# A change to a kernel

A Trainium2 kernel in Tile for eight cores. Each change is traced through the code before it is run; then its result is given, and at the end why.

## The inputs

From the reference program:

~~~python
kernel_name = 'mk_decoder_preln_d1_seqx_r4_27b6a4'
~~~

The reference program's inputs, by name, type and shape, before any split over the cores:

~~~text
x: bfloat16 [64, 128, 256]
ctx_1024: bfloat16 [64, 128, 256]
fside_Bx1xSxS2_0: bfloat16 [64, 1, 128, 128]
L0_attn_Wq: bfloat16 [256, 256]
L0_attn_bq: bfloat16 [256]
L0_attn_Wk: bfloat16 [256, 256]
L0_attn_bk: bfloat16 [256]
L0_attn_Wv: bfloat16 [256, 256]
L0_attn_bv: bfloat16 [256]
L0_attn_Wo: bfloat16 [256, 256]
L0_attn_bo: bfloat16 [256]
L0_xattn_Wq: bfloat16 [1024, 256]
L0_xattn_Wk: bfloat16 [1024, 256]
L0_xattn_Wv: bfloat16 [1024, 256]
L0_xattn_Wo: bfloat16 [256, 1024]
L0_ffn_w1: bfloat16 [1024, 256]
L0_ffn_b1: bfloat16 [1024]
L0_ffn_w2: bfloat16 [256, 1024]
L0_ffn_b2: bfloat16 [256]
~~~

## The kernel

This version passes the check below. Parts that the changes do not touch are left out, as marked.

~~~python
import numpy as np
from concourse import bass, mybir
from concourse.libnrt import PhysicalAddress
from concourse.replica_groups import get_dma_mask_from_physical, logical_to_physical_core_id
dt = mybir.dt
AF = mybir.ActivationFunctionType
ALU = mybir.AluOpType
AX = mybir.AxisListType
BF, F32, F16 = dt.bfloat16, dt.float32, dt.float16
B = 8
MAGIC = 1536.0
CORES = ("core_a", "core_b", "hbm")
def input_shard_spec():
    return {
        "x": (CORES, None, None),
        "ctx_1024": (CORES, None, None),
        "fside_Bx1xSxS2_0": (CORES, None, None, None),
    }
class View:
    def __init__(self, tile, arr, p0, p1, chain):
        self.tile, self.arr, self.p0, self.p1, self.chain = tile, arr, p0, p1, chain
    @property
    def shape(self):
        return (self.p1 - self.p0,) + self.arr.shape[1:]
    def __getitem__(self, idx):
        t = idx if isinstance(idx, tuple) else (idx,)
        a, b, _ = t[0].indices(self.p1 - self.p0)
        return View(self.tile, self.arr[(slice(None),) + t[1:]], self.p0 + a, self.p0 + b, self.chain + [("__getitem__", (idx,), {})])
    def rearrange(self, pattern, **sizes):
        lhs, rhs = [_groups(s) for s in pattern.split("->")]
        known = dict(sizes)
        for g, n in zip(lhs, self.arr.shape):
            rest = 1
            for x in g:
                rest *= known.get(x, 1)
            for x in g:
                if x not in known:
                    known[x] = n // rest
        shape = []
        for g in rhs:
            n = 1
            for x in g:
                n *= known[x]
            shape.append(n)
        return View(self.tile, self.arr.reshape(shape), self.p0, self.p1, self.chain + [("rearrange", (pattern,), sizes)])
    def unsqueeze(self, i):
        return View(self.tile, np.expand_dims(self.arr, i), self.p0, self.p1, self.chain + [("unsqueeze", (i,), {})])
    def to_broadcast(self, shape):
        return View(self.tile, np.broadcast_to(self.arr, (1,) + tuple(shape[1:])), self.p0, self.p1, self.chain + [("to_broadcast", (shape,), {})])
    def real(self):
        r = self.tile.get()
        for m, a, k in self.chain:
            r = getattr(r, m)(*a, **k)
        return r
    def region(self):
        u = np.unique(self.arr)
        return (self.p0, self.p1, int(u[0]), int(u[-1]), u)
# ... lines 58 to 70 left out
def _overlap(a, b):
    if a[0] >= b[1] or b[0] >= a[1] or a[2] > b[3] or b[2] > a[3]:
        return False
    if len(a[4]) == a[3] - a[2] + 1 and len(b[4]) == b[3] - b[2] + 1:
        return True
    return bool(np.intersect1d(a[4], b[4], assume_unique=True).size)
class Lazy:
    def __init__(self, make, shape, dtype, key=None, slots=0, psum=False):
        self.make, self.shape, self.dtype, self.key, self.slots, self.psum = make, list(shape), dtype, key, slots, psum
        self.obj = None
        self.acc = []
        self.left = 0
        self.done = 0
    def get(self):
        if self.obj is None:
            self.obj = self.make()
        return self.obj
    def full(self):
        n = 1
        for x in self.shape[1:]:
            n *= x
        return View(self, np.arange(n).reshape([1] + self.shape[1:]), 0, self.shape[0], [])
    def __getitem__(self, idx):
        return self.full()[idx]
class Pool_:
    def __init__(self, rec, pool, bufs, psum=False, lazy=True):
        self.rec, self.pool, self.bufs, self.psum, self.lazy = rec, pool, bufs, psum, lazy
    def tile(self, shape, dtype, name, tag=None, bufs=None):
        kw = {"name": name}
        if tag:
            kw["tag"] = tag
        if bufs:
            kw["bufs"] = bufs
        make = lambda: self.pool.tile(shape, dtype, **kw)
        if not self.lazy:
            t = Lazy(make, shape, dtype, psum=self.psum)
            t.get()
            return t
        return Lazy(make, shape, dtype, (id(self), tag or name), bufs or self.bufs, self.psum)
def _res(x):
    if isinstance(x, View):
        return x.real()
    if isinstance(x, Lazy):
        return x.get()
    return x
LAT = {"PE": 240.0, "ACT": 190.0, "DVE": 145.0, "POOL": 130.0, "DMA": 0.0}
PATIENCE = 300.0
class Recorder:
    def __init__(self):
        self.on = False
        self.ops = []
        self.prio = 0.0
        self.event = 0
    def engine(self, name, real):
        rec = self
        class E:
            def __getattr__(self, meth):
                def call(*a, **k):
                    if rec.on:
                        return rec.add(name, real, meth, a, k)
                    return getattr(real, meth)(*[_res(x) for x in a], **{q: _res(x) for q, x in k.items()})
                return call
        return E()
    def arrives(self, view, t):
        self.ops.append(dict(eng="DMA", calls=[], reads=[], writes=[view], dur=t, prio=-1e9, ev=-1))
    def add(self, eng, real, meth, a, k):
        writes, reads = [], []
        names = ["out"] if "out" in k else []
# ... lines 139 to 149 left out
        if eng == "PE" and last and last["eng"] == "PE" and last["ev"] == self.event and last["writes"][0].tile is writes[0].tile:
# ... lines 151 to 160 left out
    def either(self, *alts):
        if not self.on:
            return getattr(alts[0][1], alts[0][2])(**{q: _res(x) for q, x in alts[0][3].items()})
        o = None
        for eng, real, meth, k in alts:
            self.add(eng, real, meth, (), k)
            p = self.ops.pop()
            if o is None:
                o = dict(p, eng=None, alts={})
            o["alts"][eng] = (p["dur"], p["calls"])
        self.ops.append(o)
    @staticmethod
    def mode(k):
        l = k.get("lhsT")
        return l is not None and l.shape[0] == 64
    def cost(self, eng, meth, a, k, writes, reads):
# ... lines 177 to 181 left out
        ps = any(r.tile.psum for r in reads)
# ... lines 183 to 193 left out
        if eng == "DVE":
# ... lines 195 to 203 left out
            elif sb and meth in ("tensor_scalar", "tensor_copy"):
                r *= 4 if small else 2
            elif sb and meth == "tensor_tensor" and small:
                r *= 2
            return 65 + n / r + 59 * ptr
        if meth == "tensor_scalar":
            return 175 + (1.47 if ptr > 1 else 1.1) * n
        if k.get("op") == ALU.pow:
            return 330
        return 110 + 2.15 * n
    def schedule(self, free0, win):
        ops = self.ops
        deps = [set() for _ in ops]
        tiles = set()
        for i, o in enumerate(ops):
            seen = {}
            for v, wr in [(v, False) for v in o["reads"]] + [(v, True) for v in o["writes"]]:
                if not isinstance(v, View):
                    continue
                t = v.tile
                reg = v.region()
                for j, jw, jreg in t.acc:
                    if (wr or jw) and j != i and _overlap(reg, jreg):
                        deps[i].add(j)
                seen.setdefault(id(t), (t, []))[1].append((i, wr, reg))
            for t, l in seen.values():
                t.acc += l
                t.left += 1
                tiles.add(t)
        n = len(ops)
        users = [[] for _ in ops]
        cnt = [len(d) for d in deps]
        for i, d in enumerate(deps):
            for j in d:
                users[j].append(i)
        otiles = []
        for o in ops:
            s = {}
            for v in o["reads"] + o["writes"]:
                if isinstance(v, View) and v.tile.key is not None:
                    s[id(v.tile)] = v.tile
            otiles.append(list(s.values()))
# ... lines 246 to 251 left out
        def offer(i):
            for e in ops[i].get("alts") or [ops[i]["eng"]]:
                avail[e].append(i)
# ... lines 255 to 257 left out
        def finish(i, s):
# ... lines 259 to 261 left out
            for u in users[i]:
                same = ops[u]["eng"] == o["eng"]
                lat = LAT[o["eng"]] if not same or o["eng"] in ("DVE", "ACT") else 0.0
                if same and o["eng"] == "PE" and not any(isinstance(v, View) and v.tile.psum and v.tile in [w.tile for w in o["writes"]] for v in ops[u]["reads"]):
                    lat = 0.0
                ready[u] = max(ready[u], e + lat)
                cnt[u] -= 1
                if cnt[u] == 0:
                    offer(u)
            for t in otiles[i]:
                t.left -= 1
                t.done = max(t.done, e + LAT[o["eng"]])
                if t.left == 0:
                    slots[t.key].append(t.done)
# ... lines 276 to 279 left out
        while left:
            best = None
            for e in free:
                cand = []
                for i in avail[e]:
                    s = max(free[e], ready[i])
                    ok = True
                    for t in otiles[i]:
                        if id(t) not in held:
                            fl = slots.setdefault(t.key, [0.0] * t.slots)
                            if not fl:
                                ok = False
                                break
                            s = max(s, min(fl))
                    if ok and "alts" in ops[i]:
                        first = next(iter(ops[i]["alts"]))
                        if e != first and max(free[first], ready[i]) <= s + PATIENCE:
                            continue
                    if ok:
# ... lines 299 to 311 left out
            for t in otiles[i]:
                if id(t) not in held:
                    held.add(id(t))
                    fl = slots[t.key]
                    fl.remove(min(fl))
            free[e] = finish(i, s)
            left -= 1
        order = sorted((i for i in range(n) if ops[i]["calls"]), key=lambda i: (start[i], i))
        self.end = max(free.values())
        return order, start
    def emit(self, order):
        for i in order:
            for real, meth, a, k in self.ops[i]["calls"]:
                getattr(real, meth)(*[_res(x) for x in a], **{q: _res(x) for q, x in k.items()})
def kernel(tc, ins, outs):
    nc = tc.nc
    rec = Recorder()
    V, S, P, T = rec.engine("DVE", nc.vector), rec.engine("ACT", nc.scalar), rec.engine("POOL", nc.gpsimd), rec.engine("PE", nc.tensor)
    SY = rec.engine("SP", nc.sync)
    out = outs[0]
    pools = []
    def pool(name, bufs, space=None):
        cm = tc.tile_pool(name=name, bufs=bufs, **({"space": space} if space else {}))
        p = cm.__enter__()
        pools.append(cm)
        return p
    rconst = pool("const", 1)
    const = Pool_(rec, rconst, 1, lazy=False)
    wk = Pool_(rec, pool("wk", 3), 3)
    st = Pool_(rec, pool("st", 6), 6)
    big = Pool_(rec, pool("big", 2, bass.MemoryType.PSUM), 2, psum=True)
    sm = Pool_(rec, pool("sm", 4, bass.MemoryType.PSUM), 4, psum=True)
    mid_cm = tc.tile_pool(name="mid", bufs=1)
    mid = Pool_(rec, mid_cm.__enter__(), 1, lazy=False)
    def load(name, shape, ap, eng=SY, dtype=BF):
        t = (const if shape[0] == 1 or shape[1] * (shape[2] if len(shape) > 2 else 1) < 64 else mid).tile(shape, dtype, name=name)
        eng.dma_start(out=t[:], in_=ap)
        return t
    x_sb = mid.tile([128, B, 256], BF, name="x_sb")
# ... lines 351 to 355 left out
    def load_t(name, shape, ap, pl=mid):
        t = pl.tile(shape, BF, name=name)
        SY.dma_start_transpose(out=t[:], in_=ap[:, :])
        return t
# ... lines 360 to 365 left out
    W = {}
# ... lines 367 to 373 left out
    W["oT"] = load_t("xWoT", [128, 8, 256], ins["L0_xattn_Wo"])
    w1T = load_t("w1T", [128, 2, 1024], ins["L0_ffn_w1"], const)
    w2T = load_t("w2T", [128, 8, 256], ins["L0_ffn_w2"], const)
    W["w1T"] = w1T
    b1 = load("b1", [128, 8], col("L0_ffn_b1"))
    b2 = load("b2", [1, 256], row("L0_ffn_b2"))
    S.preload_act_table_set("natural_log_exp_and_others")
    def make_ident(name, dtype):
        t = const.tile([128, 128], dtype, name=name)
        P.memset(t[:], 1.0)
        P.affine_select(out=t[:], in_=t[:], pattern=[[-1, 128]], compare_op=ALU.is_equal, fill=0.0, base=0, channel_multiplier=1)
        return t
    ident = make_ident("ident", BF)
    ident16 = make_ident("ident16", F16)
    ident32 = make_ident("ident32", F32)
    cmask = const.tile([128, 128], F32, name="cmask")
    P.memset(cmask[:], 0.0)
    P.affine_select(out=cmask[:], in_=cmask[:], pattern=[[-1, 128]], compare_op=ALU.is_ge, fill=-1e30, base=0, channel_multiplier=1)
    ones1 = const.tile([1, 128], BF, name="ones1")
    V.memset(ones1[:], 1.0)
    ones1f = const.tile([1, 128], F32, name="ones1f")
    V.memset(ones1f[:], 1.0)
    nc3 = const.tile([128, 3], F32, name="nc3")
    V.memset(nc3[:, 0:2], -1.0)
    V.memset(nc3[:, 2:3], -0.25)
    magic = const.tile([128, 1], F32, name="magic")
    V.memset(magic[:], MAGIC)
    mhalf = const.tile([128, 1], F32, name="mhalf")
    V.memset(mhalf[:], -0.5)
    eps = const.tile([128, 1], F32, name="eps")
    V.memset(eps[:], 1e-5)
    def xcopy(dst, src):
        rec.either(("ACT", nc.scalar, "copy", dict(out=dst, in_=src)), ("DVE", nc.vector, "tensor_copy", dict(out=dst, in_=src)))
    def transposes(dst, blocks, idn, dtype, evac):
        n = len(blocks)
        ps = sm.tile([128, 1024], dtype, name="tp", tag="sm")
        for i, blk in enumerate(blocks):
            T.transpose(ps[:, i * 128:(i + 1) * 128], blk, idn[:])
        src = ps[:, 0:n * 128]
        if len(dst.shape) == 3:
            src = src.rearrange("p (n f) -> p n f", n=n)
        xcopy(dst, src)
    def ln_stats(mv, src):
        s6 = st.tile([128, 6], F32, name="s6")
        V.bn_stats(out=s6[:], in_=src)
        V.bn_aggr(out=mv, in_=s6[:])
    def rstd(dst, var):
        S.activation(dst, var, AF.Ln, bias=eps[:, 0:1])
        S.activation(dst, dst, AF.Exp, scale=-0.5)
    def rstd_p(dst, var):
        P.tensor_scalar(out=dst, in0=var, scalar1=1e-5, scalar2=1.0, op0=ALU.add, op1=ALU.mult)
        P.tensor_tensor(out=dst, in0=dst, in1=mhalf[:, 0:1], op=ALU.pow)
    def nbias(dst, mean, rs, eng=P):
        if eng is V:
            V.scalar_tensor_tensor(out=dst, in0=mean, scalar=-1.0, in1=rs, op0=ALU.mult, op1=ALU.mult)
        else:
            P.tensor_scalar(out=dst, in0=mean, scalar1=rs, scalar2=-1.0, op0=ALU.mult, op1=ALU.mult)
    def ln_apply(dst, src, rs, nbv, eng=P):
        k = dict(out=dst, in0=src, scalar1=rs, scalar2=nbv, op0=ALU.mult, op1=ALU.add)
        if eng is None:
            rec.either(("POOL", nc.gpsimd, "tensor_scalar", k), ("DVE", nc.vector, "tensor_scalar", k))
        else:
            eng.tensor_scalar(**k)
    mv1 = const.tile([128, B, 2], F32, name="mv1")
    rs1 = const.tile([128, B], F32, name="rs1")
    nb1 = const.tile([128, B], F32, name="nb1")
    xn = mid.tile([128, B, 256], BF, name="xn")
    xnT = mid.tile([128, 2, B * 128], BF, name="xnT")
    def ln1(lo, hi):
        hs = slice(lo, hi)
        for b in range(lo, hi):
            ln_stats(mv1[:, b, :], x_sb[:, b, :])
        rstd(rs1[:, hs], mv1[:, hs, 1])
        nbias(nb1[:, hs], mv1[:, hs, 0], rs1[:, hs], V)
        for b in range(lo, hi):
            ln_apply(xn[:, b, :], x_sb[:, b, :], rs1[:, b:b + 1], nb1[:, b:b + 1], V if b < 2 else None)
    def ln1_t(lo, hi):
        n = hi - lo
        ps = sm.tile([128, 2, n * 128], BF, name="tp", tag="sm")
        for k in range(2):
            for i in range(n):
                T.transpose(ps[:, k, i * 128:(i + 1) * 128], xn[:, lo + i, k * 128:(k + 1) * 128], ident[:])
        xcopy(xnT[:, :, lo * 128:hi * 128], ps[:])
    G = mid.tile([128, 2, 256], BF, name="G")
    Wvo = mid.tile([128, 2, 256], BF, name="Wvo")
    u_sb = const.tile([128, 2], F32, name="u_sb")
    v_sb = const.tile([128, 2], BF, name="v_sb")
    c_sb = const.tile([1, 1], BF, name="c_sb")
    bvo = const.tile([1, 256], BF, name="bvo")
    bvo_b = mid.tile([128, 256], F32, name="bvo_b")
    b2_b = const.tile([128, 256], F32, name="b2_b")
    xb = mid.tile([128, B, 256], F32, name="xb")
    def fold(dst, lt, rt):
        ps = sm.tile([128, 512], F32, name="gp", tag="sm")
        for m in range(2):
            for j in range(2):
                T.matmul(ps[:, m * 256:(m + 1) * 256], lhsT=lt[:, j, m * 128:(m + 1) * 128], rhs=rt[:, j, :], start=(j == 0), stop=(j == 1))
        xcopy(dst[:].rearrange("p a b -> p (a b)"), ps[:])
    def fold_qk():
        fold(G, WqT, WkT)
        ps = sm.tile([128, 512], F32, name="up", tag="sm")
# ... lines 475 to 482 left out
        S.copy(out=u_sb[:], in_=ps[:, 0:2])
        S.copy(out=v_sb[:], in_=ps[:, 2:4])
        S.copy(out=c_sb[:], in_=ps[0:1, 4:5])
    def fold_vo():
        fold(Wvo, WvT, Wo)
        ps = sm.tile([128, 512], F32, name="up", tag="sm")
        for j in range(2):
            T.matmul(ps[0:1, 256:512], lhsT=bv[:, j:j + 1], rhs=Wo[:, j, :], start=(j == 0), stop=(j == 1))
        V.tensor_tensor(out=bvo[:], in0=ps[0:1, 256:512], in1=bo[:], op=ALU.add)
        bps = sm.tile([128, 512], F32, name="bvo_ps", tag="sm")
        T.matmul(bps[:, 0:256], lhsT=ones1[:], rhs=bvo[:], start=True, stop=True)
        S.copy(out=bvo_b[:], in_=bps[:, 0:256])
    def mk_b2():
        bps = sm.tile([128, 512], F32, name="b2_ps", tag="sm")
        T.matmul(bps[:, 0:256], lhsT=ones1[:], rhs=b2[:], start=True, stop=True)
        xcopy(b2_b[:], bps[:, 0:256])
    def mk_xb(b):
        P.tensor_tensor(out=xb[:, b, :], in0=x_sb[:, b, :], in1=bvo_b[:], op=ALU.add)
    rr = const.tile([128, B], F32, name="rr")
    TT = mid.tile([128, 2, B * 128], BF, name="TT")
    Vp = mid.tile([128, B, 256], BF, name="Vp")
    def proj(lo, hi):
        n = (hi - lo) * 128
        for m in range(2):
            ps = sm.tile([128, 512], F32, name="Tp", tag="sm")
            for j in range(2):
                T.matmul(ps[:, 0:n], lhsT=G[:, j, m * 128:(m + 1) * 128], rhs=xnT[:, j, lo * 128:hi * 128], start=(j == 0), stop=(j == 1))
            rec.either(("ACT", nc.scalar, "activation", dict(out=TT[:, m, lo * 128:hi * 128], in_=ps[:, 0:n], func=AF.Identity, bias=u_sb[:, m:m + 1])),
                       ("DVE", nc.vector, "tensor_scalar", dict(out=TT[:, m, lo * 128:hi * 128], in0=ps[:, 0:n], scalar1=u_sb[:, m:m + 1], scalar2=None, op0=ALU.add)))
        rrp = sm.tile([128, 512], F32, name="rrp", tag="sm")
        for i in range(hi - lo):
            b = lo + i
            for j in range(2):
                T.matmul(rrp[:, i:i + 1], lhsT=xnT[:, j, b * 128:(b + 1) * 128], rhs=v_sb[:, j:j + 1], start=(j == 0), stop=False)
            T.matmul(rrp[:, i:i + 1], lhsT=ones1[:], rhs=c_sb[:], start=False, stop=True)
        S.activation(rr[:, lo:hi], rrp[:, 0:hi - lo], AF.Copy, scale=1.0 / 16.0)
    def projv(b2):
        ps = sm.tile([128, 512], F32, name="Vpp", tag="sm")
        for bb in range(2):
            b = b2 * 2 + bb
            for j in range(2):
                T.matmul(ps[:, bb * 256:(bb + 1) * 256], lhsT=xnT[:, j, b * 128:(b + 1) * 128], rhs=Wvo[:, j, :], start=(j == 0), stop=(j == 1))
        xcopy(Vp[:, b2 * 2:b2 * 2 + 2, :].rearrange("p a b -> p (a b)"), ps[:])
    Vx = mid.tile([128, B, 16, 65], BF, name="Vx")
    P.memset(Vx[:, :, :, 64:65], 1.0)
    kTs, qTs, x2Ts = {}, {}, {}
    def kpart(b, h):
        if h == 0:
            kTs[b] = wk.tile([128, 8, 128], BF, name="kT", bufs=6)
        ps = sm.tile([128, 512], F32, name="kp", tag="sm")
        for e in range(4):
            ee = 4 * h + e
            for j in range(2):
                T.matmul(ps[:, e * 128:(e + 1) * 128], lhsT=W["kT"][:, j, ee * 128:(ee + 1) * 128], rhs=ctxT[:, j, b * 128:(b + 1) * 128], start=(j == 0), stop=(j == 1))
        xcopy(kTs[b][:, 4 * h:4 * h + 4, :].rearrange("p a b -> p (a b)"), ps[:])
    def vpart(b, h):
        ps = sm.tile([128, 512], F32, name="vp", tag="sm")
        for j in range(2):
            T.matmul(ps[:], lhsT=ctxT[:, j, b * 128:(b + 1) * 128], rhs=W["vT"][:, j, h * 512:(h + 1) * 512], start=(j == 0), stop=(j == 1))
        xcopy(Vx[:, b, 8 * h:8 * h + 8, 0:64], ps[:].rearrange("p (h d) -> p h d", h=8))
    def qpart(b, h):
        if h == 0:
            qTs[b] = wk.tile([128, 8, 128], BF, name="qT")
        ps = sm.tile([128, 512], F32, name="qp", tag="sm")
        for e in range(4):
            ee = 4 * h + e
            for j in range(2):
                T.matmul(ps[:, e * 128:(e + 1) * 128], lhsT=W["qT"][:, j, ee * 128:(ee + 1) * 128], rhs=x2Ts[b][:, j, :], start=(j == 0), stop=(j == 1))
        xcopy(qTs[b][:, 4 * h:4 * h + 4, :].rearrange("p a b -> p (a b)"), ps[:])
    x1 = mid.tile([128, B, 256], F32, name="x1")
    x2 = const.tile([128, B, 256], F32, name="x2")
    xn3T = const.tile([128, 2, B * 128], F16, name="xn3T")
    amax = const.tile([128, B], F32, name="amax")
    def self_steps(b):
        bs = slice(b * 128, (b + 1) * 128)
        ps = sm.tile([128, 512], F32, name="rawp", tag="sm")
        for j in range(2):
            T.matmul(ps[:, 0:128], lhsT=TT[:, j, bs], rhs=xnT[:, j, bs], start=(j == 0), stop=(j == 1))
        raw = wk.tile([128, 128], F32, name="raw")
        rec.either(("ACT", nc.scalar, "activation", dict(out=raw[:], in_=ps[:, 0:128], func=AF.Identity, bias=rr[:, b:b + 1], scale=1.0 / 16.0)),
                   ("DVE", nc.vector, "tensor_scalar", dict(out=raw[:], in0=ps[:, 0:128], scalar1=1.0 / 16.0, scalar2=rr[:, b:b + 1], op0=ALU.mult, op1=ALU.add)))
        yield
        nm = st.tile([128, 3], F32, name="nm")
        wsc = wk.tile([128, 128], F32, name="wsc")
        V.tensor_tensor_reduce(out=wsc[:], in0=raw[:], in1=cmask[:], op0=ALU.add, op1=ALU.max, scale=1.0, scalar=-1e30, accum_out=nm[:, 0:1])
        c64 = wk.tile([128, 64], F32, name="c64")
        crs = wk.tile([128, 32], F32, name="crs")
        r4 = raw[:].rearrange("p (a c) -> p a c", c=4)
        c2 = c64[:].rearrange("p (a c) -> p a c", c=2)
        P.tensor_tensor(out=c2, in0=r4[:, :, 0:2], in1=r4[:, :, 2:4], op=ALU.add)
        P.tensor_tensor(out=crs[:], in0=c2[:, :, 0], in1=c2[:, :, 1], op=ALU.add)
        yield
        m8 = wk.tile([128, 64], F32, name="m8")
        work = wk.tile([128, 128], F32, name="work")
        cur = raw
        for it in range(8):
            V.max(out=m8[:, it * 8:(it + 1) * 8], in_=cur[:])
            if it < 7:
                V.match_replace(out=work[:], in_to_replace=m8[:, it * 8:(it + 1) * 8], in_values=cur[:], imm_value=-1e30)
                cur = work
            yield
        V.tensor_reduce(out=nm[:, 2:3], in_=crs[:], axis=AX.X, op=ALU.max)
        P.tensor_scalar(out=nm[:, 1:2], in0=m8[:, 0:1], scalar1=0.0, scalar2=1.0, op0=ALU.max, op1=ALU.mult)
        sp = wk.tile([128, 128], F32, name="sp")
        V.scalar_tensor_tensor(out=sp[:], in0=raw[:], scalar=m8[:, 63:64], in1=raw[:], op0=ALU.is_ge, op1=ALU.mult)
        nb = st.tile([128, 3], F32, name="nb")
        P.tensor_tensor(out=nb[:], in0=nm[:], in1=nc3[:], op=ALU.mult)
        yield
        z = st.tile([128, 3], F32, name="z")
        pw = wk.tile([128, 128], BF, name="pw")
        psx = wk.tile([128, 128], BF, name="psx")
        pc = wk.tile([128, 32], BF, name="pc")
        S.activation(pw[:], wsc[:], AF.Exp, bias=nb[:, 0:1], accum_out=z[:, 0:1])
        S.activation(psx[:], sp[:], AF.Exp, bias=nb[:, 1:2], accum_out=z[:, 1:2])
        S.activation(pc[:], crs[:], AF.Exp, bias=nb[:, 2:3], scale=0.25, accum_out=z[:, 2:3])
        yield
        rz = st.tile([128, 3], F32, name="rz")
        V.reciprocal(out=rz[:], in_=z[:])
        A = wk.tile([128, 128], BF, name="A")
        A1 = wk.tile([128, 128], F32, name="A1")
        A2 = wk.tile([128, 128], F32, name="A2")
        A3 = wk.tile([128, 128], F32, name="A3")
        P.tensor_scalar(out=A1[:], in0=pw[:], scalar1=rz[:, 0:1], scalar2=1.0 / 3.0, op0=ALU.mult, op1=ALU.mult)
        P.tensor_scalar(out=A2[:], in0=psx[:], scalar1=rz[:, 1:2], scalar2=1.0 / 3.0, op0=ALU.mult, op1=ALU.mult)
        P.tensor_scalar(out=A3[:].rearrange("p (a c) -> p a c", c=4), in0=pc[:].unsqueeze(2).to_broadcast([128, 32, 4]), scalar1=rz[:, 2:3], scalar2=1.0 / 12.0,
                        op0=ALU.mult, op1=ALU.mult)
        P.tensor_tensor(out=A1[:], in0=A1[:], in1=A2[:], op=ALU.add)
        P.tensor_tensor(out=A[:], in0=A1[:], in1=A3[:], op=ALU.add)
        yield
        AT = wk.tile([128, 128], BF, name="AT")
        transposes(AT[:], [A[:]], ident, BF, S)
        yield
        po = sm.tile([128, 512], F32, name="avp", tag="sm")
        T.matmul(po[:, 0:256], lhsT=AT[:], rhs=Vp[:, b, :], start=True, stop=True)
        V.tensor_tensor(out=x1[:, b, :], in0=po[:, 0:256], in1=xb[:, b, :], op=ALU.add)
        yield
        mv = st.tile([128, 2], F32, name="l2mv")
        ln_stats(mv[:], x1[:, b, :])
        yield
        rs = st.tile([128, 1], F32, name="l2rs")
        rstd_p(rs[:], mv[:, 1:2])
        yield
        nbv = st.tile([128, 1], F32, name="l2nb")
        nbias(nbv[:], mv[:, 0:1], rs[:])
        xo = wk.tile([128, 256], BF, name="l2xo")
        ln_apply(xo[:], x1[:, b, :], rs[:, 0:1], nbv[:, 0:1], None)
        yield
        x2Ts[b] = wk.tile([128, 2, 128], BF, name="x2T")
        transposes(x2Ts[b][:], [xo[:, k * 128:(k + 1) * 128] for k in range(2)], ident, BF, S)
    NSELF = 20
    Sp, NM, PX, PT, CN = {}, {}, {}, {}, {}
    def s_part(y):
        b, g = y // 2, y % 2
        sp_ = Sp[y] = big.tile([128, 2, 4, 128], F32, name="sps", tag="big")
        for par in range(2):
            T.matmul(sp_[:, par], lhsT=ident[:], rhs=mask_sb[:, b, :].unsqueeze(1).to_broadcast([128, 4, 128]), start=True, stop=False, skip_group_check=True)
        for j in range(4):
            for par in range(2):
                pr = slice(par * 64, par * 64 + 64)
                T.matmul(sp_[:, par, j, :], lhsT=qTs[b][pr, 4 * g + j, :], rhs=kTs[b][pr, 4 * g + j, :], start=False, stop=False, skip_group_check=True)
        NM[y] = st.tile([128, 8], BF, name="negm")
        V.tensor_reduce(out=NM[y][:], in_=sp_[:].rearrange("p a j k -> p (a j) k"), axis=AX.X, op=ALU.max, negate=True)
    def e_part(y):
        sp_ = Sp.pop(y)
        for par in range(2):
            T.matmul(sp_[:, par], lhsT=ident[:], rhs=NM[y][:, 4 * par:4 * par + 4].unsqueeze(2).to_broadcast([128, 4, 128]), start=False, stop=True, skip_group_check=True)
        PX[y] = wk.tile([128, 2, 4, 128], BF, name="px", bufs=2)
        S.activation(PX[y][:], sp_[:], AF.Exp)
    def t_part(y):
        PT[y] = wk.tile([128, 2, 4, 128], BF, name="pt")
        px = PX.pop(y)
        transposes(PT[y][:].rearrange("p a j k -> p (a j) k"), [px[:, i // 4, i % 4, :] for i in range(8)], ident, BF, S)
    def pv(y):
        b, g = y // 2, y % 2
        if g == 0:
            CN[b] = wk.tile([128, 16, 64], BF, name="cn")
        for q in range(2):
            op = sm.tile([128, 512], F32, name="ops", tag="sm")
            for i in range(4):
                hh = 4 * q + i
                par, j = hh % 2, hh // 2
                T.matmul(op[:, i * 65:i * 65 + 65], lhsT=PT[y][:, par, j, :], rhs=Vx[:, b, 8 * g + hh, :], start=True, stop=True)
            ov = op[:, 0:260].rearrange("p (h d) -> p h d", d=65)
            rz = st.tile([128, 4], F32, name="rzx")
            V.reciprocal(out=rz[:], in_=ov[:, :, 64])
            V.tensor_tensor(out=CN[b][:, 8 * g + 4 * q:8 * g + 4 * q + 4, :], in0=ov[:, :, 0:64],
                            in1=rz[:].unsqueeze(2).to_broadcast([128, 4, 64]), op=ALU.mult)
    WP = {}
    def out_half(b, g):
        cT = wk.tile([128, 4, 128], BF, name="cTh")
        cnf = CN[b][:].rearrange("p h d -> p (h d)")
        transposes(cT[:], [cnf[:, (4 * g + e) * 128:(4 * g + e + 1) * 128] for e in range(4)], ident, BF, S)
        if g == 0:
            WP[b] = sm.tile([128, 512], F32, name="wop", tag="sm")
        for e in range(4):
            T.matmul(WP[b][:, 0:256], lhsT=cT[:, e, :], rhs=W["oT"][:, 4 * g + e, :], start=(g == 0 and e == 0), stop=(g == 1 and e == 3))
        if g == 1:
            V.tensor_tensor(out=x2[:, b, :], in0=WP[b][:, 0:256], in1=x1[:, b, :], op=ALU.add)
    def out_steps(b):
        bs = slice(b * 128, (b + 1) * 128)
        if b < B - 1:
            cT = wk.tile([128, 8, 128], BF, name="cT")
            cnf = CN[b][:].rearrange("p h d -> p (h d)")
            transposes(cT[:], [cnf[:, e * 128:(e + 1) * 128] for e in range(8)], ident, BF, S)
        yield
        if b < B - 1:
            po = sm.tile([128, 512], F32, name="wop", tag="sm")
            for e in range(8):
                T.matmul(po[:, 0:256], lhsT=cT[:, e, :], rhs=W["oT"][:, e, :], start=(e == 0), stop=(e == 7))
            V.tensor_tensor(out=x2[:, b, :], in0=po[:, 0:256], in1=x1[:, b, :], op=ALU.add)
        yield
        mv = st.tile([128, 2], F32, name="l3mv")
        ln_stats(mv[:], x2[:, b, :])
        rs = st.tile([128, 1], F32, name="l3rs")
        (rstd if b >= B - 2 else rstd_p)(rs[:], mv[:, 1:2])
        yield
        nbv = st.tile([128, 1], F32, name="l3nb")
        nbias(nbv[:], mv[:, 0:1], rs[:], V if b >= B - 2 else P)
        xo = wk.tile([128, 256], F16, name="l3xo")
        ln_apply(xo[:], x2[:, b, :], rs[:, 0:1], nbv[:, 0:1], V if b >= B - 2 else None)
        yield
        V.tensor_reduce(out=amax[:, b:b + 1], in_=xo[:], axis=AX.X, op=ALU.max, apply_absolute_value=True)
        transposes(xn3T[:, :, bs], [xo[:, k * 128:(k + 1) * 128] for k in range(2)], ident16, F16, S)
    def part_max(dst, src):
        ps = sm.tile([128, 512], F32, name="pmx", tag="sm")
        T.transpose(ps[0:1, 0:128], src, ident32[:])
        t1 = st.tile([1, 1], F32, name="t1")
        V.tensor_reduce(out=t1[:], in_=ps[0:1, 0:128], axis=AX.X, op=ALU.max)
        return t1
    def bcast(dst, src, op=None, const_=0.0, mul=1.0):
        ps = sm.tile([128, 512], F32, name="bcp", tag="sm")
        T.matmul(ps[:, 0:1], lhsT=ones1f[:], rhs=src, start=True, stop=True)
        V.tensor_scalar(out=dst, in0=ps[:, 0:1], scalar1=const_, scalar2=mul, op0=ALU.max, op1=ALU.mult)
    wsc_ = const.tile([128, 2], F32, name="wsc_")
    winv = const.tile([128, 2], F32, name="winv")
    wm = const.tile([128, 2], F32, name="wm")
    wmx = const.tile([128, 2, 4], F32, name="wmx")
    def wmax(i):
        f = (w1T, w2T)[i][:].rearrange("p a b -> p (a b)")
        for c in range(4):
            V.tensor_reduce(out=wmx[:, i, c:c + 1], in_=f[:, c * 512:(c + 1) * 512], axis=AX.X, op=ALU.max, apply_absolute_value=True)
    def quant_w():
        V.tensor_reduce(out=wm[:], in_=wmx[:], axis=AX.X, op=ALU.max)
        for i in range(2):
            t1 = part_max(None, wm[:, i:i + 1])
            bcast(wsc_[:, i:i + 1], t1[:], const_=1e-6, mul=1.0 / 127.0)
        V.reciprocal(out=winv[:], in_=wsc_[:])
        for i, w in enumerate((w1T, w2T)):
            tq = wk.tile([128, 2048], F16, name="tq", bufs=2)
            for c in range(4):
                f = lambda t: t[:].rearrange("p a b -> p (a b)")[:, c * 512:(c + 1) * 512]
                P.tensor_scalar(out=tq[:, c * 512:(c + 1) * 512], in0=f(w), scalar1=winv[:, i:i + 1], scalar2=MAGIC, op0=ALU.mult, op1=ALU.add)
                P.tensor_scalar(out=f(w), in0=tq[:, c * 512:(c + 1) * 512], scalar1=-MAGIC, scalar2=1.0, op0=ALU.add, op1=ALU.mult)
    gx_mine, gh_mine = (const.tile([1, 16], F32, name=n) for n in ("gx_mine", "gh_mine"))
    gx_all, gh_all = (const.tile([1, 8, 16], F32, name=n) for n in ("gx_all", "gh_all"))
    ev = []
    def at(t, fn, *a):
        ev.append((t, len(ev), fn, a))
    at(-30, ln1, 0, 1)
    at(-29, fold_qk)
    at(-28, ln1_t, 0, 1)
    at(-27, proj, 0, 1)
    at(-7.45, ln1, 1, 2)
    at(-7.44, ln1_t, 1, 2)
    at(-7.43, proj, 1, 2)
    at(-6.9, wmax, 0)
    at(-6.9, wmax, 1)
    at(-6.2, fold_vo)
    for b in range(B):
        at(-6.1 + b * 0.8, mk_xb, b)
    at(-6.0, projv, 0)
    at(-5.9, ln1, 2, 4)
    at(-5.8, ln1_t, 2, 4)
    at(-5.7, proj, 2, 4)
    at(-3.5, projv, 1)
    at(-4.0, ln1, 4, 8)
    at(-3.0, ln1_t, 4, 8)
    at(-2.6, proj, 4, 8)
    at(-2.0, projv, 2)
    at(-1.5, projv, 3)
    at(9.5, quant_w)
    at(9.6, mk_b2)
    def clear_exchange():
        for t, n in ((gx_all, 128), (gh_all, 128), (gx_mine, 16), (gh_mine, 16)):
            v = t[:] if n == 16 else t[:].rearrange("p a b -> p (a b)")
            P.tensor_scalar(out=v, in0=amax[0:1, 4:5].to_broadcast([1, n]), scalar1=0.0, scalar2=0.0, op0=ALU.max, op1=ALU.min)
    at(13.5, clear_exchange)
    for g in range(2):
        at(2 * (B - 1) + g + 1.5, out_half, B - 1, g)
    for b in range(B):
        g = self_steps(b)
        s0 = 2 * b - 8.4 if b else -7.5
        for i in range(NSELF):
            at(s0 + i * (0.32 if b else 0.25), next, g, None)
        for h in range(2):
            at(2 * b - 4 + h * 0.5, kpart, b, h)
            at(2 * b - 3 + h * 0.5, vpart, b, h)
            at(2 * b - 1.6 + h * 0.1, qpart, b, h)
        g = out_steps(b)
        for i, t in enumerate((3.5, 4.1, 4.5, 4.9, 5.3)):
            at(2 * b + t, next, g, None)
    for y in range(2 * B):
        at(y - 1, s_part, y)
        at(y - 0.2, e_part, y)
        at(y + 0.6, t_part, y)
        at(y + 1.4, pv, y)
    for view, t in ((x_sb[:, 0:2, :], 3400.0), (x_sb[:, 2:4, :], 3800.0), (x_sb[:, 4:8, :], 4600.0), (WqT[:], 5200.0), (WkT[:], 5800.0), (bq[:], 6000.0), (bk[:], 6100.0),
                    (WvT[:], 6700.0), (Wo[:], 7000.0), (ctxT[:], 9300.0), (W["kT"][:], 11600.0), (bv[:], 11800.0), (bo[:], 11900.0), (W["vT"][:], 14100.0), (W["qT"][:], 16400.0),
                    (mask_sb[:], 17900.0), (W["oT"][:], 20200.0), (w1T[:], 22500.0), (w2T[:], 24800.0), (b1[:], 25000.0), (b2[:], 25100.0)):
        rec.arrives(view, t)
    rec.on = True
    for t, _, fn, a in sorted(ev, key=lambda e: e[:2]):
        rec.prio, rec.event = t, rec.event + 1
        fn(*a)
    rec.on = False
    order, when = rec.schedule({"PE": 3000.0, "ACT": 2000.0, "DVE": 1000.0, "POOL": 5500.0}, {"PE": 100.0})
    print("SCHED", rec.end)
    E_ = mybir.EngineType
    with tc.manual_schedule(engines={E_.PE, E_.Activation, E_.DVE, E_.Pool}):
        rec.emit(order)
    mid_cm.__exit__(None, None, None)
    ffn_cm = tc.tile_pool(name="ffn", bufs=1, reuse_waits="tile")
    ffn = ffn_cm.__enter__()
    GR = [list(range(8))]
    def gmax(local, name):
        ps = sm.tile([128, 512], F32, name="pmx", tag="sm")
        T.transpose(ps[0:1, 0:128], local, ident32[:])
        mine, every = {"gx": (gx_mine, gx_all), "gh": (gh_mine, gh_all)}[name]
        mine, every = mine.get(), every.get()
        V.tensor_reduce(out=mine[:, 0:1], in_=ps[0:1, 0:128], axis=AX.X, op=ALU.max)
        with tc.collective(replica_groups=GR, shared_outs=[every[:]], sems=1) as cc:
            (recv,) = cc.sems
            inc = cc.remote_dma_broadcast_einops(every[:], mine[:], remote_sem=recv, repeat="R p f -> S p R f")
            cc.wait_inc(recv, inc, acquire=[every[:]])
        t2 = const.tile([1, 1], F32, name=name + "t2")
        V.tensor_reduce(out=t2[:], in_=every[:, :, 0], axis=AX.X, op=ALU.max)
        s = const.tile([128, 1], F32, name=name + "s")
        bcast(s[:], t2[:], const_=1e-6, mul=1.0 / 127.0)
        inv = const.tile([128, 1], F32, name=name + "inv")
        V.reciprocal(out=inv[:], in_=s[:])
        return s, inv
    am = const.tile([128, 1], F32, name="am")
    V.tensor_reduce(out=am[:], in_=amax[:], axis=AX.X, op=ALU.max)
    sx, sxi = gmax(am[:, 0:1], "gx")
    sc1 = const.tile([128, 1], F32, name="sc1")
    V.tensor_tensor(out=sc1[:], in0=sx[:], in1=wsc_[:, 0:1], op=ALU.mult)
    b1s = const.tile([128, 8], F32, name="b1s")
    V.tensor_scalar(out=b1s[:], in0=b1[:], scalar1=sc1[:, 0:1], scalar2=None, op0=ALU.mult)
    xq = ffn.tile([128, 2, B * 128], BF, name="xq")
    for n in range(2):
        tq = ffn.tile([128, 2, 512], F16, name="tqx", bufs=2)
        V.tensor_scalar(out=tq[:], in0=xn3T[:, :, n * 512:(n + 1) * 512], scalar1=sxi[:, 0:1], scalar2=MAGIC, op0=ALU.mult, op1=ALU.add)
        V.tensor_scalar(out=xq[:, :, n * 512:(n + 1) * 512], in0=tq[:], scalar1=MAGIC, scalar2=None, op0=ALU.subtract)
    hT = ffn.tile([128, 8, B * 128], F16, name="hT")
    hmax = const.tile([128, 8], F32, name="hmax")
    for e in range(8):
        ps = big.tile([128, 1024], F32, name="hp", tag="big")
        for n in range(2):
            for j in range(2):
                T.matmul(ps[:, n * 512:(n + 1) * 512], lhsT=W["w1T"][:, j, e * 128:(e + 1) * 128], rhs=xq[:, j, n * 512:(n + 1) * 512], start=(j == 0), stop=(j == 1))
        S.activation(hT[:, e, :], ps[:], AF.Gelu, bias=b1s[:, e:e + 1], scale=sc1[:, 0:1])
        V.tensor_reduce(out=hmax[:, e:e + 1], in_=hT[:, e, :], axis=AX.X, op=ALU.max, apply_absolute_value=True)
    hm = const.tile([128, 1], F32, name="hm")
    V.tensor_reduce(out=hm[:], in_=hmax[:], axis=AX.X, op=ALU.max)
    sh, shi = gmax(hm[:, 0:1], "gh")
    sc2 = const.tile([128, 1], F32, name="sc2")
    V.tensor_tensor(out=sc2[:], in0=sh[:], in1=wsc_[:, 1:2], op=ALU.mult)
    yo = ffn.tile([128, B, 256], BF, name="yo")
    P.tensor_scalar(out=b2_b[:], in0=b2_b[:], scalar1=sc2[:, 0:1], scalar2=1.0, op0=ALU.mult, op1=ALU.mult)
    for b in range(B):
        P.tensor_tensor(out=x2[:, b, :], in0=x2[:, b, :], in1=b2_b[:], op=ALU.add)
    gat = ffn.tile([128, 8, B, 256], BF, name="gat")
    for b in range(B):
        cs = slice(b * 128, (b + 1) * 128)
        tq = ffn.tile([128, 8, 128], F16, name="tq2", bufs=3)
        hq = ffn.tile([128, 8, 128], BF, name="hq", bufs=3)
        if b < 2:
            V.tensor_scalar(out=tq[:], in0=hT[:, :, cs], scalar1=shi[:, 0:1], scalar2=MAGIC, op0=ALU.mult, op1=ALU.add)
        else:
            S.activation(tq[:], hT[:, :, cs], AF.Identity, scale=shi[:, 0:1], bias=magic[:, 0:1])
        V.tensor_scalar(out=hq[:], in0=tq[:], scalar1=MAGIC, scalar2=None, op0=ALU.subtract)
        po = sm.tile([128, 512], F32, name="yp", tag="sm")
        for e in range(8):
            T.matmul(po[:, 0:256], lhsT=hq[:, e, :], rhs=w2T[:, e, :], start=(e == 0), stop=(e == 7))
        V.scalar_tensor_tensor(out=yo[:, b, :], in0=po[:, 0:256], scalar=sc2[:, 0:1], in1=x2[:, b, :], op0=ALU.mult, op1=ALU.add)
    NCH = 4
    with tc.collective(replica_groups=GR, shared_outs=[gat[:]], sems=NCH) as cc:
        for arm in tc.SwitchCoreId([mybir.EngineType.Pool, mybir.EngineType.SP], n=128):
            rank = arm.logical % 8
            tgt_phys = logical_to_physical_core_id(arm.logical - rank, arm.node_id_4)
            pa = PhysicalAddress.from_phys(tgt_phys, node_id=arm.node_id_4)
            mask = get_dma_mask_from_physical(arm.pa.phys, tgt_phys)
            if rank == 0:
                cc.wait_entry_barrier(synchronizes=[gat[:]])
                tot = sum(bin(get_dma_mask_from_physical(logical_to_physical_core_id(arm.logical + r, arm.node_id_4), tgt_phys)).count("1") for r in range(1, 8))
                with tc.manual_schedule(engines={mybir.EngineType.SP}):
                    for c in range(NCH):
                        lo, hi = c * (B // NCH), (c + 1) * (B // NCH)
                        SY.dma_start(out=out[lo:hi].rearrange("b q d -> q b d"), in_=yo[:, lo:hi])
                        cc.wait_inc(cc.sems[c], tot, acquire=[gat[:, 1:8, lo:hi, :]])
                        for r in range(1, 8):
                            SY.dma_start(out=out[B * r + lo:B * r + hi].rearrange("b q d -> q b d"), in_=gat[:, r, lo:hi])
            else:
                for c in range(NCH):
                    bsl = slice(c * (B // NCH), (c + 1) * (B // NCH))
                    cc.remote_dma(gat[:, rank, bsl, :], yo[:, bsl, :], remote_sem=cc.sems[c], pid=pa.pnc, routing_id=pa.rid, dma_engine_mask=mask)
    ffn_cm.__exit__(None, None, None)
    for cm in reversed(pools):
        cm.__exit__(None, None, None)
~~~

## The check

Each version is built for the chip and then run in the instruction-level simulator with its race detector on. The run must end, and the outputs must be finite and agree with the reference within bounds. A version can fail by a data race, a semaphore race, a deadlock, NaN or inf, wrong values, a read of memory that it has not written, or a refusal by the build. The simulator fills memory that was never written with NaN and refuses most reads of bytes that still belong to an earlier tile. Tile gives a tile its slot at its first write; tiles of one tag take their slots in the order in which the code first writes them, while other ready work may be reordered; a deadlock over slots is found when the kernel is built.

## Change 1, to the kernel above

~~~diff
--- before.py
+++ after.py
@@ -779,8 +779,9 @@
             at(2 * b - 3 + h * 0.5, vpart, b, h)
             at(2 * b - 1.6 + h * 0.1, qpart, b, h)
         g = out_steps(b)
+        late = 2.5 if 3 <= b < B - 1 else 0.0
         for i, t in enumerate((3.5, 4.1, 4.5, 4.9, 5.3)):
-            at(2 * b + t, next, g, None)
+            at(2 * b + t + late, next, g, None)
     for y in range(2 * B):
         at(y - 1, s_part, y)
         at(y - 0.2, e_part, y)
@@ -804,7 +805,11 @@
     ffn_cm = tc.tile_pool(name="ffn", bufs=1, reuse_waits="tile")
     ffn = ffn_cm.__enter__()
     GR = [list(range(8))]
-    def gmax(local, name):
+    def keep_warm(n):
+        ps = sm.tile([128, 512], F32, name="idle", tag="sm")
+        for _ in range(n):
+            T.matmul(ps[:], lhsT=ident[:], rhs=W["w1T"][:, 0, 0:512], start=True, stop=True)
+    def gmax(local, name, warm):
         ps = sm.tile([128, 512], F32, name="pmx", tag="sm")
         T.transpose(ps[0:1, 0:128], local, ident32[:])
         mine, every = {"gx": (gx_mine, gx_all), "gh": (gh_mine, gh_all)}[name]
@@ -814,57 +819,65 @@
             (recv,) = cc.sems
             inc = cc.remote_dma_broadcast_einops(every[:], mine[:], remote_sem=recv, repeat="R p f -> S p R f")
             cc.wait_inc(recv, inc, acquire=[every[:]])
+        keep_warm(warm[0])
         t2 = const.tile([1, 1], F32, name=name + "t2")
         V.tensor_reduce(out=t2[:], in_=every[:, :, 0], axis=AX.X, op=ALU.max)
         s = const.tile([128, 1], F32, name=name + "s")
         bcast(s[:], t2[:], const_=1e-6, mul=1.0 / 127.0)
+        keep_warm(warm[1])
         inv = const.tile([128, 1], F32, name=name + "inv")
         V.reciprocal(out=inv[:], in_=s[:])
         return s, inv
-    am = const.tile([128, 1], F32, name="am")
-    V.tensor_reduce(out=am[:], in_=amax[:], axis=AX.X, op=ALU.max)
-    sx, sxi = gmax(am[:, 0:1], "gx")
-    sc1 = const.tile([128, 1], F32, name="sc1")
-    V.tensor_tensor(out=sc1[:], in0=sx[:], in1=wsc_[:, 0:1], op=ALU.mult)
-    b1s = const.tile([128, 8], F32, name="b1s")
-    V.tensor_scalar(out=b1s[:], in0=b1[:], scalar1=sc1[:, 0:1], scalar2=None, op0=ALU.mult)
-    xq = ffn.tile([128, 2, B * 128], BF, name="xq")
-    for n in range(2):
-        tq = ffn.tile([128, 2, 512], F16, name="tqx", bufs=2)
-        V.tensor_scalar(out=tq[:], in0=xn3T[:, :, n * 512:(n + 1) * 512], scalar1=sxi[:, 0:1], scalar2=MAGIC, op0=ALU.mult, op1=ALU.add)
-        V.tensor_scalar(out=xq[:, :, n * 512:(n + 1) * 512], in0=tq[:], scalar1=MAGIC, scalar2=None, op0=ALU.subtract)
-    hT = ffn.tile([128, 8, B * 128], F16, name="hT")
-    hmax = const.tile([128, 8], F32, name="hmax")
-    for e in range(8):
-        ps = big.tile([128, 1024], F32, name="hp", tag="big")
+    with tc.manual_schedule(engines={E_.PE}):
+        am = const.tile([128, 1], F32, name="am")
+        V.tensor_reduce(out=am[:], in_=amax[:], axis=AX.X, op=ALU.max)
+        sx, sxi = gmax(am[:, 0:1], "gx", (5, 5))
+        sc1 = const.tile([128, 1], F32, name="sc1")
+        V.tensor_tensor(out=sc1[:], in0=sx[:], in1=wsc_[:, 0:1], op=ALU.mult)
+        b1s = const.tile([128, 8], F32, name="b1s")
+        V.tensor_scalar(out=b1s[:], in0=b1[:], scalar1=sc1[:, 0:1], scalar2=None, op0=ALU.mult)
+        xq = ffn.tile([128, 2, B * 128], BF, name="xq")
         for n in range(2):
-            for j in range(2):
-                T.matmul(ps[:, n * 512:(n + 1) * 512], lhsT=W["w1T"][:, j, e * 128:(e + 1) * 128], rhs=xq[:, j, n * 512:(n + 1) * 512], start=(j == 0), stop=(j == 1))
-        S.activation(hT[:, e, :], ps[:], AF.Gelu, bias=b1s[:, e:e + 1], scale=sc1[:, 0:1])
-        V.tensor_reduce(out=hmax[:, e:e + 1], in_=hT[:, e, :], axis=AX.X, op=ALU.max, apply_absolute_value=True)
-    hm = const.tile([128, 1], F32, name="hm")
-    V.tensor_reduce(out=hm[:], in_=hmax[:], axis=AX.X, op=ALU.max)
-    sh, shi = gmax(hm[:, 0:1], "gh")
-    sc2 = const.tile([128, 1], F32, name="sc2")
-    V.tensor_tensor(out=sc2[:], in0=sh[:], in1=wsc_[:, 1:2], op=ALU.mult)
-    yo = ffn.tile([128, B, 256], BF, name="yo")
-    P.tensor_scalar(out=b2_b[:], in0=b2_b[:], scalar1=sc2[:, 0:1], scalar2=1.0, op0=ALU.mult, op1=ALU.mult)
-    for b in range(B):
-        P.tensor_tensor(out=x2[:, b, :], in0=x2[:, b, :], in1=b2_b[:], op=ALU.add)
-    gat = ffn.tile([128, 8, B, 256], BF, name="gat")
-    for b in range(B):
-        cs = slice(b * 128, (b + 1) * 128)
-        tq = ffn.tile([128, 8, 128], F16, name="tq2", bufs=3)
-        hq = ffn.tile([128, 8, 128], BF, name="hq", bufs=3)
-        if b < 2:
-            V.tensor_scalar(out=tq[:], in0=hT[:, :, cs], scalar1=shi[:, 0:1], scalar2=MAGIC, op0=ALU.mult, op1=ALU.add)
-        else:
-            S.activation(tq[:], hT[:, :, cs], AF.Identity, scale=shi[:, 0:1], bias=magic[:, 0:1])
-        V.tensor_scalar(out=hq[:], in0=tq[:], scalar1=MAGIC, scalar2=None, op0=ALU.subtract)
-        po = sm.tile([128, 512], F32, name="yp", tag="sm")
+            tq = ffn.tile([128, 2, 512], F16, name="tqx", bufs=2)
+            V.tensor_scalar(out=tq[:], in0=xn3T[:, :, n * 512:(n + 1) * 512], scalar1=sxi[:, 0:1], scalar2=MAGIC, op0=ALU.mult, op1=ALU.add)
+            V.tensor_scalar(out=xq[:, :, n * 512:(n + 1) * 512], in0=tq[:], scalar1=MAGIC, scalar2=None, op0=ALU.subtract)
+        hT = ffn.tile([128, 8, B * 128], F16, name="hT")
+        hmax = const.tile([128, 9], F32, name="hmax")
         for e in range(8):
-            T.matmul(po[:, 0:256], lhsT=hq[:, e, :], rhs=w2T[:, e, :], start=(e == 0), stop=(e == 7))
-        V.scalar_tensor_tensor(out=yo[:, b, :], in0=po[:, 0:256], scalar=sc2[:, 0:1], in1=x2[:, b, :], op0=ALU.mult, op1=ALU.add)
+            ps = big.tile([128, 1024], F32, name="hp", tag="big")
+            for n in range(2):
+                for j in range(2):
+                    T.matmul(ps[:, n * 512:(n + 1) * 512], lhsT=W["w1T"][:, j, e * 128:(e + 1) * 128], rhs=xq[:, j, n * 512:(n + 1) * 512], start=(j == 0), stop=(j == 1))
+            parts = [slice(0, 1024)] if e < 7 else [slice(0, 512), slice(512, 1024)]
+            for i, q in enumerate(parts):
+                S.activation(hT[:, e, q], ps[:, q], AF.Gelu, bias=b1s[:, e:e + 1], scale=sc1[:, 0:1])
+                V.tensor_reduce(out=hmax[:, e + i:e + i + 1], in_=hT[:, e, q], axis=AX.X, op=ALU.max, apply_absolute_value=True)
+        keep_warm(9)
+        hm = const.tile([128, 1], F32, name="hm")
+        V.tensor_reduce(out=hm[:], in_=hmax[:], axis=AX.X, op=ALU.max)
+        sh, shi = gmax(hm[:, 0:1], "gh", (5, 5))
+        sc2 = const.tile([128, 1], F32, name="sc2")
+        V.tensor_tensor(out=sc2[:], in0=sh[:], in1=wsc_[:, 1:2], op=ALU.mult)
+        yo = ffn.tile([128, B, 256], BF, name="yo")
+        P.tensor_scalar(out=b2_b[:], in0=b2_b[:], scalar1=sc2[:, 0:1], scalar2=1.0, op0=ALU.mult, op1=ALU.mult)
+        for b in range(4, B):
+            P.tensor_tensor(out=x2[:, b, :], in0=x2[:, b, :], in1=b2_b[:], op=ALU.add)
+        gat = ffn.tile([128, 8, B, 256], BF, name="gat")
+        for b in range(B):
+            cs = slice(b * 128, (b + 1) * 128)
+            tq = ffn.tile([128, 8, 128], F16, name="tq2", bufs=3)
+            hq = ffn.tile([128, 8, 128], BF, name="hq", bufs=3)
+            if b < 2:
+                V.tensor_scalar(out=tq[:], in0=hT[:, :, cs], scalar1=shi[:, 0:1], scalar2=MAGIC, op0=ALU.mult, op1=ALU.add)
+            else:
+                S.activation(tq[:], hT[:, :, cs], AF.Identity, scale=shi[:, 0:1], bias=magic[:, 0:1])
+            V.tensor_scalar(out=hq[:], in0=tq[:], scalar1=MAGIC, scalar2=None, op0=ALU.subtract)
+            po = sm.tile([128, 512], F32, name="yp", tag="sm")
+            for e in range(8):
+                T.matmul(po[:, 0:256], lhsT=hq[:, e, :], rhs=w2T[:, e, :], start=(e == 0), stop=(e == 7 and b >= 4))
+            if b < 4:
+                T.matmul(po[:, 0:256], lhsT=ones1[:], rhs=b2[:], start=False, stop=True)
+            V.scalar_tensor_tensor(out=yo[:, b, :], in0=po[:, 0:256], scalar=sc2[:, 0:1], in1=x2[:, b, :], op0=ALU.mult, op1=ALU.add)
     NCH = 4
     with tc.collective(replica_groups=GR, shared_outs=[gat[:]], sems=NCH) as cc:
         for arm in tc.SwitchCoreId([mybir.EngineType.Pool, mybir.EngineType.SP], n=128):
~~~

### Trace

1. The diff, hunk by hunk.
 - `late = 2.5 if 3 <= b < B - 1 else 0.0`: moves the five `out_steps(b)` events for b = 3..6. It touches the times of accesses to `CN`, `cT`, `x2`, `xo`, `amax` and `xn3T`.
 - `keep_warm(n)`: a new PSUM tile "idle", tag "sm" (4 slots), written by n matmuls from `ident` and `W["w1T"]`.
 - `gmax` gains `warm` and two `keep_warm` calls.
 - The FFN moves into `tc.manual_schedule(engines={E_.PE})`.
 - `hmax` grows to 9 columns, and e = 7 is split in halves.
 - `b2_b` is added to `x2` for b = 4..7 only. For b < 4 a K = 1 matmul `ones1` × `b2` joins the accumulation.

2. The moved events. `at` stores `(t, len(ev), fn, a)`, and the recording loop runs `for t, _, fn, a in sorted(ev, key=lambda e: e[:2])`. Times therefore set the order in which operations are recorded. In `schedule`, the accesses in `t.acc` come from earlier operations, and `if (wr or jw) and j != i and _overlap(reg, jreg): deps[i].add(j)` ties a later operation to an earlier one. Recording order thus decides whether a pair is read-after-write or write-after-read.

3. The numbers for `out_steps`, old then new.
 - b = 0: 3.5 to 5.3, unchanged.
 - b = 2: 7.5 to 9.3, unchanged.
 - b = 3: 9.5 to 11.3, becomes 12.0 to 13.8.
 - b = 4: 11.5 to 13.3, becomes 14.0 to 15.8.
 - b = 6: 15.5 to 17.3, becomes 18.0 to 19.8.
 - b = 7: 17.5 to 19.3, unchanged.

4. Does `CN` run out of its 3 "cn" slots? `CN[b]` is first written by `pv(2b)` at 2b + 1.4. Its transposes for a late b are recorded at 2b + 6.0, and `CN[b+3]` is first written at 2b + 7.4. For b = 4 these are 14.0 and 15.4. The reader is recorded before the fourth tile is needed, and it waits on no later `cn` tile, so no cycle appears here.

5. Which fixed-time events read something that `out_steps` writes? `out_half(7, g)` at 15.5 and 16.5 reads `CN[7]`, written by `pv(14)` at 15.4 and `pv(15)` at 16.4; these hold. `quant_w` (9.5) and `mk_b2` (9.6) read only weights and biases. The remaining one is `at(13.5, clear_exchange)`.

6. `clear_exchange` runs `P.tensor_scalar(out=v, in0=amax[0:1, 4:5].to_broadcast([1, n]), scalar1=0.0, scalar2=0.0, op0=ALU.max, op1=ALU.min)`. It reads partition 0, column 4 of `amax`. Column 4 is written by `V.tensor_reduce(out=amax[:, b:b + 1], ...)` in the last stage of `out_steps(4)`. Before the change that stage stood at 13.3, ahead of 13.5, so the read depended on the write. After it, the stage stands at 15.8 and the read is recorded first.

7. Is there another writer of column 4? `amax = const.tile([128, B], F32, name="amax")` is followed by no memset. The left-out parts before that line cannot name this tile, and the changed code adds no write. The columns written by 13.5 are b = 0 (5.3), 1 (7.3) and 2 (9.3); b = 3 comes at 13.8. Nothing has written column 4.

8. Could the scheduler still run the reduce first? When the write at 15.8 is processed, `t.acc` already holds the read. `wr` is true and the regions meet at column 4, so the write gains a dependency on the read. The four reads carry no dependency on any `amax` write. `emit` follows that order under `manual_schedule` for all four engines. Every schedule therefore performs the read before the write, and the bytes read are still the fill of unwritten memory. The Pool operation has no producer to wait for, so it may even precede every write of the tile.

9. Does the arithmetic hide it? `max` with 0 and then `min` with 0 were meant to give zeros from any finite value. Of the results, `gmax` overwrites only column 0 of `gx_mine`, and of `every` later `every[:, :, 0]` alone is read, so a NaN might not reach the output. That does not undo the read itself, which the check counts as a fault.

10. `keep_warm`: is the operand shape legal? lhsT is [128,128] bf16, rhs [128,512] bf16, and the output is 512 fp32 = 2048 bytes, one bank, within the one-bank limit of the Trainium skill's PSUM page. Each matmul has start and stop, and nothing reads the result. `w1T` is rewritten by `quant_w`, recorded at 9.5, well before. In PE order the sm tiles of one `gmax` call are pmx, idle, bcp, idle; each reader there is a DVE operation whose inputs come from earlier PE work, so the four slots recycle. No cycle is found.

11. The `hmax` split: for e = 0..6 column e is written; for e = 7, i = 0 writes column 7 and i = 1 writes column 8. All nine are written before the reduce that makes `hm`. The halves [0:512] and [512:1024] are the two matmul banks of `hp`.

12. The bias: for b < 4 the chain is e = 0 with start, e = 1..7 without stop, then the K = 1 matmul with stop, over the same 256 columns. The result is (h·w2 + b2)·sc2 + x2. For b ≥ 4 it is h·w2·sc2 + (x2 + b2·sc2), the same value. `b2` is a [1,256] bf16 const tile and `ones1` is [1,128] bf16; both are loaded before, as `mk_b2` shows. The values agree.

13. The manual PE block encloses `tc.collective`. The printed lines show no PE instruction in that collective, so no wait there depends on later PE work. How the builder treats the nesting is not printed; no fault follows from it.

14. Weighing: the tail edits, the slots and the bias come out consistent. The delayed `out_steps(4)` leaves the exchange clear reading `amax[0:1, 4:5]` before its only writer, on every schedule. The forecast is a failure by a read of unwritten memory, with the simulator reporting the NaN on the way as the nearest alternative.

Verdict before the run: it reads memory that it has not written, or goes out of bounds (chance of passing: 4 in 100).

### Result

The version read memory that it had not written, or went out of bounds.

~~~text
concourse.bass_interp.WorkerFailure: Worker process crashed during simulation: 1 (exit code 1), 2 (exit code 1), 3 (exit code 1), 4 (exit code 1), 5 (exit code 1), 6 (exit code 1), 7 (exit code 1), 8 (exit code 1)
Worker 1 raised RuntimeError: Attempt to read data for sbuf tensor amax_202 (id: 56) accessed memory that's uninitialized
(The other workers' errors are in this exception's `raised`, and on stderr.)
~~~

## Trying a fix

Steps 6 to 8 found this fault: `amax_202` is the tile `amax`, read by `clear_exchange` at 13.5 before column 4 is written at 15.8. The clear needs a column already written; column 2, at 9.3, keeps both `late` and the clear's event time.

~~~diff
--- before.py
+++ after.py
@@ -766,5 +766,5 @@
         for t, n in ((gx_all, 128), (gh_all, 128), (gx_mine, 16), (gh_mine, 16)):
             v = t[:] if n == 16 else t[:].rearrange("p a b -> p (a b)")
-            P.tensor_scalar(out=v, in0=amax[0:1, 4:5].to_broadcast([1, n]), scalar1=0.0, scalar2=0.0, op0=ALU.max, op1=ALU.min)
+            P.tensor_scalar(out=v, in0=amax[0:1, 2:3].to_broadcast([1, n]), scalar1=0.0, scalar2=0.0, op0=ALU.max, op1=ALU.min)
     at(13.5, clear_exchange)
     for g in range(2):
~~~

The reduce into column 2 is recorded at 9.3, before the clear at 13.5, so all four reads depend on it and the clamps yield zeros. The clear may start earlier, but its outputs have no other use in the recorded part. The remaining risk is a second fault hidden behind the crash, in the collectives inside `manual_schedule` or in the `keep_warm` tiles; the slot counts and bias arithmetic weigh towards a pass. Chance of passing: 88 in 100.

The patched version passed the check.

The pass confirms that a read of a column recorded as written at 9.3 closes the fault; the patched version was not run on a chip. The patch cures the order rather than quieting the check. It gives up nothing that `late` or the rest of the change set out to do, but the clear no longer waits for the fifth image's reduction. Columns 0 and 1, written at 5.3 and 7.3, would serve too.

## Why change 1 failed

The rule that decides the case is in `schedule`: it ties an operation only to overlapping ones recorded earlier, and `sorted(ev, key=lambda e: e[:2])` sets that order. Before the change, a margin of 0.2 between the last stage of `out_steps(4)` and the clear was the only protection.

By the code only the checker objects to the failing version; no chip run is shown. Whatever the clear left in the exchange tiles reaches no result.

The trace in hindsight. The cause was reached; steps 6 to 8 decided it, and the times in steps 3 to 7 recount correctly.

Step 5 is false in "read only weights and biases". `quant_w` also reads `wmx`, and through its helpers `ident32` and `ones1f`; `mk_b2` also reads `ones1`. No printed line of `out_steps` writes any of these, so the conclusion stands.

Step 7 claims too much in "cannot name this tile": the left-out lines inside `fold_qk` run when the event is recorded, after `amax` exists, so their position does not exclude them. The message shows that no such write came before the read. Step 9's "only column 0 of `gx_mine`" is too narrow: column 0 of `gh_mine` is overwritten as well, and the broadcasts overwrite all of `gx_all` and `gh_all`.

Step 12 is false in "both are loaded before": only `b2` is loaded, while `ones1` is filled by `V.memset(ones1[:], 1.0)`. Both are written before use, so its conclusion stands.

Step 8 rests on partly left-out `add` and `schedule`, and step 13 left the builder's nesting open. The patched version passed with one column index altered, which settles the doubts of steps 4 and 10 to 13 for the build and simulator. No second fault showed.

To carry over. When a recorded event is moved to another time, list every tile region it reads or writes and check that each read of an overlapping region is still recorded after the write it needs, including reads made only to obtain zeros.
